# A change to a kernel

A Trainium2 kernel in raw Bass. Each change is traced through the code before it is run; then its result is given, and at the end why.

## The inputs

From the reference program:

~~~python
kernel_name = 'mk_decoder_preln_d2_seqx_r8_0bd736'
~~~

The reference program's inputs, by name, type and shape:

~~~text
x: float32 [16, 256, 128]
ctx_512: float32 [16, 64, 64]
L0_attn_in_proj_w: float32 [512, 128]
L0_attn_conv_w: float32 [256, 1, 4]
L0_attn_conv_b: float32 [256]
L0_attn_x_proj_w: float32 [40, 256]
L0_attn_dt_proj_w: float32 [256, 8]
L0_attn_dt_proj_b: float32 [256]
L0_attn_A_log: float32 [256, 16]
L0_attn_D: float32 [256]
L0_attn_out_proj_w: float32 [128, 256]
L0_attn_gate_w: float32 [8, 128]
L0_attn_w1: float32 [8, 512, 128]
L0_attn_w2: float32 [8, 128, 512]
L0_xattn_Wk: float32 [128, 128]
L0_xattn_bk: float32 [128]
L0_xattn_Wq: float32 [128, 128]
L0_xattn_bq: float32 [128]
L0_xattn_Wv: float32 [128, 128]
L0_xattn_bv: float32 [128]
L0_xattn_Wck: float32 [64, 128]
L0_xattn_bck: float32 [128]
L0_xattn_Wcq: float32 [128, 128]
L0_xattn_bcq: float32 [128]
L0_xattn_Wcv: float32 [64, 128]
L0_xattn_bcv: float32 [128]
L0_xattn_Wp: float32 [128, 128]
L0_xattn_bp: float32 [128]
L0_ffn_clip_x: float32 [1]
L0_ffn_clip_down: float32 [1]
L0_ffn_w_gate: float32 [352, 128]
L0_ffn_w_up: float32 [352, 128]
L0_ffn_w_down: float32 [128, 352]
L1_attn_w_in: float32 [128, 128]
L1_attn_w_out: float32 [128, 128]
L1_attn_w_gate: float32 [128, 128]
L1_attn_b_gate: float32 [128]
L1_attn_log_decay: float32 [64]
L1_attn_frequency: float32 [64]
L1_attn_coupling: float32 [4, 16, 16]
L1_attn_w_mlp1: float32 [512, 128]
L1_attn_b_mlp1: float32 [512]
L1_attn_w_mlp2: float32 [128, 512]
L1_attn_b_mlp2: float32 [128]
L1_attn_ln1_g: float32 [128]
L1_attn_ln1_b: float32 [128]
L1_attn_ln2_g: float32 [128]
L1_attn_ln2_b: float32 [128]
L1_xattn_ln1_g: float32 [128]
L1_xattn_ln1_b: float32 [128]
L1_xattn_ln2_g: float32 [128]
L1_xattn_ln2_b: float32 [128]
L1_xattn_a1_wq: float32 [16, 128, 32]
L1_xattn_a1_wk: float32 [16, 128, 32]
L1_xattn_a1_wv: float32 [16, 128, 32]
L1_xattn_a1_li1_w: float32 [512, 128]
L1_xattn_a1_li1_b: float32 [128]
L1_xattn_a1_lnx_g: float32 [128]
L1_xattn_a1_lnx_b: float32 [128]
L1_xattn_a1_lny_g: float32 [128]
L1_xattn_a1_lny_b: float32 [128]
L1_xattn_a1_ln3_g: float32 [128]
L1_xattn_a1_ln3_b: float32 [128]
L1_xattn_a1_li2_w: float32 [128, 512]
L1_xattn_a1_li2_b: float32 [512]
L1_xattn_a1_li3_w: float32 [512, 128]
L1_xattn_a1_li3_b: float32 [128]
L1_xattn_a2_wq: float32 [16, 128, 32]
L1_xattn_a2_wk: float32 [16, 64, 32]
L1_xattn_a2_wv: float32 [16, 64, 32]
L1_xattn_a2_li1_w: float32 [512, 128]
L1_xattn_a2_li1_b: float32 [128]
L1_xattn_a2_lnx_g: float32 [128]
L1_xattn_a2_lnx_b: float32 [128]
L1_xattn_a2_lny_g: float32 [64]
L1_xattn_a2_lny_b: float32 [64]
L1_xattn_a2_ln3_g: float32 [128]
L1_xattn_a2_ln3_b: float32 [128]
L1_xattn_a2_li2_w: float32 [128, 512]
L1_xattn_a2_li2_b: float32 [512]
L1_xattn_a2_li3_w: float32 [512, 128]
L1_xattn_a2_li3_b: float32 [128]
L1_ffn_Wr: float32 [8, 128]
L1_ffn_W1: float32 [8, 512, 128]
L1_ffn_W2: float32 [8, 128, 256]
~~~

## The kernel

This version passes the check below. Parts that the changes do not touch are left out, as marked.

~~~python
import math
from contextlib import ExitStack
import concourse.bass as bass
from concourse import mybir
F32 = mybir.dt.float32
BF16 = mybir.dt.bfloat16
I32 = mybir.dt.int32
U32 = mybir.dt.uint32
ACT = mybir.ActivationFunctionType
ALU = mybir.AluOpType
AX_X = mybir.AxisListType.X
P = 128
NB, L = 16, 256
NT = NB * L // P
# ... lines 15 to 17 left out
def wait(eng, sem, value):
    if isinstance(value, int) and value <= 0:
        return
    eng.wait_ge(sem, value)
def turns(eng, n, first=1, last=0):
    for t in range(min(first, n)):
        yield t
    if n - last > first:
        with eng.Fori(first, n - last) as t:
            yield t
    for t in range(max(first, n - last), n):
        yield t
class Steps:
# ... lines 31 to 34 left out
    def begin(self, turn):
        if isinstance(turn, int):
            if self.origin is None:
                self.base += self.n
            else:
                assert self.n == self.per_turn or self.n == 0, (self.n, self.per_turn)
                self.base = self.origin + turn * self.per_turn if not isinstance(self.turn, int) else self.base + self.n
# ... lines 42 to 50 left out
    def done(self, ins):
        self.n += 1
        ins.then_inc(self.sem, 1)
    def sync(self):
        self.eng.wait_ge(self.sem, self.base + self.n)
# ... lines 56 to 61 left out
class Scope:
# ... lines 63 to 69 left out
    def sb(self, name, shape, dt=F32):
        return self.ctx.enter_context(self.nc.sbuf_tensor(self.prefix + name, shape, dt))
    def ps(self, name, shape, dt=F32):
        return self.ctx.enter_context(self.nc.psum_tensor(self.prefix + name, shape, dt))
# ... lines 74 to 80 left out
class Norm:
# ... lines 82 to 98 left out
    def rows(self, nc, ve, st, turn, src, dst):
        if isinstance(turn, int) and turn == 0:
# ... lines 101 to 113 left out
def identity(nc, eng, ident, sem):
    eng.memset(ident, 0.0).then_inc(sem, 1)
    eng.wait_ge(sem, 1)
    eng.affine_select(out=ident, in_=ident, compare_op=ALU.not_equal, fill=1.0, base=0,
                      pattern=[[-1, ident.shape[-1]]], channel_multiplier=1).then_inc(sem, 1)
def mixture(nc, xres, ident, dram, tag, experts, chunks, glu, src=None):
    G = 4
    N = NT // G
    HK = chunks // 2 if glu else chunks
    E = experts
    with ExitStack() as ctx:
        sc = Scope(nc, ctx, tag)
# ... lines 126 to 143 left out
        hidP = [sc.ps(f"hidP{s}", [P, 2, G * P]) for s in range(2)]
        outP = [sc.ps(f"outP{s}", [P, G, C]) for s in range(2)]
        turnP = sc.ps("turnP", [P, G * P])
        gateP = sc.ps("gateP", [P, G, E])
# ... lines 148 to 176 left out
        def rows(buf, t, g):
            i = t * G + g
            return buf[:, i, :] if isinstance(i, int) else buf[:, bass.ds(i, 1), :]
        @block.vector
        def _(ve):
            st = Steps(ve, step)
            st.do(nc.vector.memset(flag[:], 0.0))
            def front(t):
                wait(ve, turned, t)
                if src is None:
                    norm.rows(nc, ve, st, t, lambda g: rows(xres, t, g), lambda g: xn[:, g, :])
                else:
                    for g in range(G):
                        st.done(nc.vector.tensor_copy(xn[:, g, :], rows(src, t, g)))
                st.sync()
                nc.vector.tensor_copy(flag[:, 0:1], xn[:, 0, 0:1]).then_inc(normed, 1)
# ... lines 193 to 216 left out
            def add(t, e):
                ve.wait_ge(expert, t * E + e + 1)
                wait(ve, added, t * E + e)
                for g in range(G):
                    ins = nc.vector.scalar_tensor_tensor(
                        out=rows(xres, t, g), in0=outP[e % 2][:, g, :].unsqueeze(1) if not isinstance(t, int) else outP[e % 2][:, g, :],
# ... lines 223 to 230 left out
            front(0)
            for t in turns(ve, N, last=1):
                st.begin(t)
                route(t)
                for e in range(E):
# ... lines 236 to 240 left out
                    if e == E // 2 and not (isinstance(t, int) and t == N - 1):
                        front(t + 1)
                add(t, E - 1)
        @block.scalar
        def _(ac):
# ... lines 246 to 250 left out
            for t in turns(ac, N, last=1):
# ... lines 252 to 264 left out
                if not (isinstance(t, int) and t == N - 1):
                    turn_in(t + 1)
        @block.tensor
        def _(pe):
            pe.wait_ge(weights, 48)
            def front(t):
                pe.wait_ge(normed, t + 1)
                wait(pe, xT_ready, t)
                for g in range(G):
                    ins = nc.tensor.transpose(turnP[:, g * P:(g + 1) * P], xn[:, g, :], ident[:])
                ins.then_inc(turned, 1)
# ... lines 276 to 289 left out
            front(0)
            for t in turns(pe, N, last=1):
# ... lines 292 to 296 left out
                for e in range(E):
# ... lines 298 to 300 left out
                    if e == E // 2 and not (isinstance(t, int) and t == N - 1):
                        front(t + 1)
# ... lines 303 to 321 left out
def mamba(nc, xres, x2, ident, dram):
    NS, GN = 16, 4
    NG = NS // GN
    TAPS = 4
    with ExitStack() as ctx:
        sc = Scope(nc, ctx, "s1_")
        win = sc.sb("win", [P, 512])
        conv = sc.sb("conv", [P, TAPS, 256])
        wtap = sc.sb("wtap", [P, TAPS, 256])
        convb = sc.sb("convb", [P, 2])
        xp_bc = sc.sb("xp_bc", [P, 2, 32])
        xp_dt = sc.sb("xp_dt", [P, 2, 8])
        dtw = sc.sb("dtw", [8, 256])
        dtb = sc.sb("dtb", [P, 2])
        alog = sc.sb("alog", [P, 2, NS])
        aneg = sc.sb("aneg", [P, 2, NS])
        dskip = sc.sb("dskip", [P, 2])
        wout = sc.sb("wout", [P, 2, C])
        sel = sc.sb("sel", [96, 32, P], BF16)
        norm = Norm(sc, "n_", TB)
        cell = sc.sb("cell", [P, 2])
        h = sc.sb("h", [P, TB, C])
        xn = [sc.sb(f"xn{s}", [P, TB, C]) for s in range(2)]
        sq = sc.sb("sq", [P, TB, C])
        ss = sc.sb("ss", [P, TB])
        rr = sc.sb("rr", [P, TB])
        xnT = sc.sb("xnT", [P, TAPS - 1 + L])
        u = [sc.sb(f"u{s}", [P, 2, L]) for s in range(2)]
        sres = [sc.sb(f"sres{s}", [P, 2, L]) for s in range(2)]
        dtT = sc.sb("dtT", [8, L])
        bc = sc.sb("bc", [32, L])
        bcr = sc.sb("bcr", [32, L])
        bcm = sc.sb("bcm", [32, L], BF16)
        bc3 = [sc.sb(f"bc3{s}", [96, L], BF16) for s in range(2)]
        pos = sc.sb("pos", [P, 2, L])
        mag = sc.sb("mag", [P, 2, L])
        em = sc.sb("em", [P, 2, L])
        lost = sc.sb("lost", [P, 2, L])
        lg = sc.sb("lg", [P, 2, L])
# ... lines 361 to 368 stand in the diff
        oss = sc.sb("oss", [P, TB])
        orr = sc.sb("orr", [P, TB])
        bcP = [sc.ps(f"bcP{s}", [P, GN, L]) for s in range(2)]
# ... lines 372 to 378 stand in the diff
                 "bc3_ready", "pool_step", "pre_ready", "mag_ready", "em_ready", "lg_ready", "pos_ready", "plus_ready",
                 "delta_ready", "du_ready", "decayed", "bc_ready", "bc_used", "scanned", "summed", "yT_ready",
                 "out_ready", "oss_ready", "orr_ready", "o_ready", "x2_ready")
        S = {n: sc.sem(n) for n in names}
        block = ctx.enter_context(nc.Block())
        def rows(buf, t):
            return buf[:, TB * t:TB * t + TB, :] if isinstance(t, int) else buf[:, bass.ds(t * TB, TB), :]
        def row(buf, t, g):
            i = t * TB + g
            return buf[:, i, :] if isinstance(i, int) else buf[:, bass.ds(i, 1), :]
        def batches(eng):
            for j in turns(eng, NB // 2, last=1):
                for s in range(2):
                    yield 2 * j + s, s, not (isinstance(j, int) and j == NB // 2 - 1 and s == 1)
        LOADED = 16 * 13
        @block.sync
        def _(sp):
            pairs = [(conv[:, k, :], dram["s1_conv"][k:k + 1, :].to_broadcast([P, 256])) for k in range(TAPS)]
            pairs += [(win[:], dram["s1_win"]), (convb[:], dram["s1_convb"]), (xp_bc[:], dram["s1_xp_bc"]),
                      (xp_dt[:], dram["s1_xp_dt"]), (dtw[:], dram["s1_dt"]), (dtb[:], dram["s1_dtb"]),
                      (alog[:], dram["s1_alog"]), (dskip[:], dram["s1_d"]), (wout[:], dram["s1_out"])]
            assert load_all(sp, S["weights"], pairs) == LOADED
        @block.gpsimd
        def _(pool):
            pool.memset(sel[:], 0.0).then_inc(S["zeroed"], 1)
            pool.memset(xnT[:, 0:TAPS - 1], 0.0).then_inc(S["zeroed"], 1)
            for c in range(2):
                pool.memset(decay[c][:, :, 0:1], 0.0).then_inc(S["zeroed"], 1)
            pool.wait_ge(S["zeroed"], 4)
            for q in range(3):
                pool.affine_select(out=sel[32 * q:32 * q + 32], in_=sel[32 * q:32 * q + 32],
                                   compare_op=ALU.not_equal, fill=1.0, base=0, pattern=[[-1, 32], [0, P]],
                                   channel_multiplier=1).then_inc(S["selected"], 1)
                pool.wait_ge(S["selected"], q + 1)
            norm.setup(pool)
            st = Steps(pool, S["pool_step"])
            st.begin(0)
            st.do(nc.gpsimd.memset(cell[:], 0.0))
            spare = cell[0:1, :]
            def front(t, s):
                norm.root(nc, pool, t)
                pool.wait_ge(S["ss_ready"], t + 1)
                st.done(nc.gpsimd.tensor_tensor(rr[:], ss[:], norm.power[:, :, 0], ALU.pow))
                st.hold(spare)
                nc.gpsimd.tensor_scalar(rr[:], rr[:], 1e12, math.sqrt(C), ALU.min, ALU.mult).then_inc(S["rr_ready"], 1)
                pool.wait_ge(S["bc_copied"], t + 1)
                wait(pool, S["bc_ready"], (t - 1) * 2 * NG)
                st.hold(spare)
                st.do(nc.gpsimd.tensor_copy(bc3[s][0:32, :], bc[:]))
                st.done(nc.gpsimd.tensor_tensor(bcr[:], bc[:], bc3[s][0:32, :], ALU.subtract))
                st.hold(spare)
                st.done(nc.gpsimd.tensor_copy(bc3[s][32:64, :], bcr[:]))
                st.hold(spare)
                st.do(nc.gpsimd.tensor_copy(bcm[:], bcr[:]))
                nc.gpsimd.tensor_tensor(bc3[s][64:96, :], bcr[:], bcm[:], ALU.subtract).then_inc(S["bc3_ready"], 1)
                pool.wait_ge(S["bc3_ready"], t + 1)
                st.hold(spare)
            def lost_part(t):
                pool.wait_ge(S["em_ready"], t + 1)
                pool.wait_ge(S["plus_ready"], t + 1)
                st.hold(spare)
# ... lines 440 to 469 stand in the diff
                st.hold(spare)
                nc.gpsimd.tensor_scalar(orr[:], orr[:], 1e12, math.sqrt(C), ALU.min, ALU.mult).then_inc(S["orr_ready"], 1)
            front(0, 0)
            lost_part(0)
            for t, s, more in batches(pool):
                st.begin(t)
                if not (isinstance(t, int) and t == 0):
# ... lines 477 to 486 stand in the diff
            ac.wait_ge(S["weights"], LOADED)
            nc.scalar.activation(aneg[:], alog[:], ACT.Exp).then_inc(S["setup"], 1)
            def front(t, s):
                ac.wait_ge(S["turned"], t + 1)
                wait(ac, S["projected"], 2 * t)
                nc.scalar.activation(xnT[:, TAPS - 1:], turnP, ACT.Copy).then_inc(S["xnT_ready"], 1)
                ac.wait_ge(S["projected"], 2 * t + 1)
                wait(ac, S["yT_ready"], t - 1)
                for c in range(2):
                    ins = nc.scalar.activation(u[s][:, c, :], xmP[:, c, :], ACT.Silu, bias=convb[:, c:c + 1])
                ins.then_inc(S["u_ready"], 1)
                ac.wait_ge(S["projected"], 2 * t + 2)
                nc.scalar.activation(sres[s][:], resP[:], ACT.Silu).then_inc(S["sres_ready"], 1)
                ac.wait_ge(S["dbl_ready"], t + 1)
                nc.scalar.activation(dtT[:], dblP[0:8, 1, :], ACT.Copy).then_inc(S["dt_copied"], 1)
                wait(ac, S["bc3_ready"], t)
                nc.scalar.activation(bc[:], dblP[0:32, 0, :], ACT.Copy).then_inc(S["bc_copied"], 1)
            def soft(t):
                ac.wait_ge(S["plus_ready"], t + 1)
                for c in range(2):
                    ins = nc.scalar.activation(mag[:, c, :], xmP[:, c, :], ACT.Abs, bias=dtb[:, c:c + 1])
                ins.then_inc(S["mag_ready"], 1)
                ac.wait_ge(S["mag_ready"], t + 1)
                wait(ac, S["pos_ready"], t)
                nc.scalar.activation(em[:], mag[:], ACT.Exp, scale=-1.0).then_inc(S["em_ready"], 1)
                ac.wait_ge(S["em_ready"], t + 1)
                nc.scalar.activation(lg[:], em[:], ACT.Ln, bias=1.0).then_inc(S["lg_ready"], 1)
            def decays(t):
                ac.wait_ge(S["delta_ready"], t + 1)
                if isinstance(t, int) and t == 0:
                    ac.wait_ge(S["setup"], 2)
                    ac.wait_ge(S["zeroed"], 4)
                for c in range(2):
                    wait(ac, S["scanned"], 2 * t + c - 1)
                    for n in range(NS):
                        ins = nc.scalar.activation(decay[c][:, n, 1:], delta[:, c, 1:], ACT.Exp, scale=aneg[:, c, n:n + 1])
                    ins.then_inc(S["decayed"], 1)
            front(0, 0)
            soft(0)
            for t, s, more in batches(ac):
                decays(t)
                if more:
                    front(t + 1, 1 - s)
                    soft(t + 1)
        @block.tensor
        def _(pe):
            pe.wait_ge(S["weights"], LOADED)
            def spread(t, s, k):
                r = t * 2 * NG + k
                wait(pe, S["bc_used"], r - 1)
                if k == 0:
                    pe.wait_ge(S["bc3_ready"], t + 1)
                for n in range(GN):
                    ins = nc.tensor.matmul(bcP[k % 2][:, n, :], sel[:, GN * k + n, :], bc3[s][:], start=True, stop=True)
                ins.then_inc(S["bc_ready"], 1)
            def front(t, s):
                pe.wait_ge(S["xn_ready"], t + 1)
                wait(pe, S["xnT_ready"], t)
                for g in range(TB):
                    ins = nc.tensor.transpose(turnP[:, g * P:(g + 1) * P], xn[s][:, g, :], ident[:])
                ins.then_inc(S["turned"], 1)
                pe.wait_ge(S["xnT_ready"], t + 1)
                wait(pe, S["delta_ready"], t)
                for c in range(2):
                    for k in range(TAPS):
                        ins = nc.tensor.matmul(xmP[:, c, :], wtap[:, k, c * P:(c + 1) * P], xnT[:, k:k + L],
                                               start=(k == 0), stop=(k == TAPS - 1))
                ins.then_inc(S["projected"], 1)
                wait(pe, S["sres_ready"], t)
                for c in range(2):
                    ins = nc.tensor.matmul(resP[:, c, :], win[:, 256 + c * P:256 + (c + 1) * P], xnT[:, TAPS - 1:],
# ... lines 558 to 569 stand in the diff
            def out(t):
                pe.wait_ge(S["yT_ready"], t + 1)
                wait(pe, S["o_ready"], t)
                for g in range(TB):
                    for c in range(2):
# ... lines 575 to 592 stand in the diff
            ve.wait_ge(S["setup"], 1)
            nc.vector.tensor_scalar(aneg[:], aneg[:], -1.0, None, ALU.mult).then_inc(S["setup"], 1)
            st = Steps(ve, S["step"])
            st.begin(0)
            for k in range(TAPS):
                ins = nc.vector.tensor_tensor(wtap[:, k, :], win[:, 0:256], conv[:, k, :], ALU.mult)
            ins.then_inc(S["setup"], 1)
            def front1(t):
                norm.rows(nc, ve, st, t, lambda g: row(xres, t, g), lambda g: h[:, g, :])
                st.sync()
                for g in range(TB):
                    ins = nc.vector.tensor_tensor_reduce(sq[:, g, :], h[:, g, :], h[:, g, :], 1.0, 0.0, ALU.mult,
                                                         ALU.add, ss[:, g:g + 1])
                    if g < TB - 1:
                        st.done(ins)
                ins.then_inc(S["ss_ready"], 1)
                ve.tensor_tensor(rows(xres, t), rows(xres, t), h[:], ALU.add)
            def front2(t, s):
                ve.wait_ge(S["rr_ready"], t + 1)
                wait(ve, S["turned"], t)
                for g in range(TB):
                    ins = nc.vector.tensor_scalar(xn[s][:, g, :], h[:, g, :], rr[:, g:g + 1], None, ALU.mult)
                ins.then_inc(S["xn_ready"], 1)
            def front3(t):
                ve.wait_ge(S["pre_ready"], t + 1)
                for c in range(2):
                    ins = nc.vector.tensor_scalar(pos[:, c, :], xmP[:, c, :], dtb[:, c:c + 1], 0.0, ALU.add, ALU.max)
                ins.then_inc(S["plus_ready"], 1)
            def front4(t, s):
                ve.wait_ge(S["lg_ready"], t + 1)
                ve.wait_ge(S["pos_ready"], t + 1)
                wait(ve, S["decayed"], 2 * t)
                nc.vector.tensor_tensor(delta[:], pos[:], lg[:], ALU.add).then_inc(S["delta_ready"], 1)
                ve.wait_ge(S["delta_ready"], t + 1)
                nc.vector.tensor_tensor(du[:], delta[:], u[s][:], ALU.mult).then_inc(S["du_ready"], 1)
            def inputs(t, g):
                r = t * 2 * NG + g
                ve.wait_ge(S["bc_ready"], r + 1)
                wait(ve, S["summed"], (t - 1) * NG + g + 1)
# ... lines 632 to 638 stand in the diff
                ins.then_inc(S["bc_used"], 1)
            def scan(t, c):
                ve.wait_ge(S["decayed"], 2 * t + c + 1)
# ... lines 642 to 655 stand in the diff
                ins.then_inc(S["bc_used"], 1)
            def gate(t, s):
                ve.wait_ge(S["summed"], t * NG + NG)
                ve.wait_ge(S["sres_ready"], t + 1)
# ... lines 660 to 666 stand in the diff
                ve.wait_ge(S["out_ready"], t + 1)
                nc.vector.tensor_tensor(o[:], outP, xn[s][:], ALU.add).then_inc(S["o_ready"], 1)
                ve.wait_ge(S["o_ready"], t + 1)
                for g in range(TB):
                    ins = nc.vector.tensor_tensor_reduce(osq[:, g, :], o[:, g, :], o[:, g, :], 1.0, 0.0, ALU.mult,
                                                         ALU.add, oss[:, g:g + 1])
                    if g < TB - 1:
                        st.done(ins)
                ins.then_inc(S["oss_ready"], 1)
            def out2(t):
                ve.wait_ge(S["orr_ready"], t + 1)
                for g in range(TB):
                    ins = nc.vector.tensor_scalar(row(x2, t, g), o[:, g, :], orr[:, g:g + 1], None, ALU.mult)
                ins.then_inc(S["x2_ready"], 1)
            front1(0)
            front2(0, 0)
            front3(0)
            front4(0, 0)
            for t, s, more in batches(ve):
                st.begin(t)
# ... lines 687 to 713 stand in the diff
    with ExitStack() as ctx:
        x2 = Scope(nc, ctx, "").sb("x2", [P, NT, C])
        mamba(nc, xres, x2, ident, dram)
        mixture(nc, xres, ident, dram, "m1_", 8, 4, False, src=x2)
def normalise(nc, tag, src, hat, affine=None, add_to=None, dst=None, twice=False):
    G = 4
    NORMS = (2 if affine else 1) + twice
    N = NT // G
    with ExitStack() as ctx:
        sc = Scope(nc, ctx, tag)
        norm = Norm(sc, "n_", G)
        gain = sc.sb("gain", [P, 2, C])
        loaded = sc.sem("loaded")
        step = sc.sem("step")
        block = ctx.enter_context(nc.Block())
        def row(buf, t, g):
            i = t * G + g
            return buf[:, i, :] if isinstance(i, int) else buf[:, bass.ds(i, 1), :]
        def rows(buf, t):
            return buf[:, G * t:G * t + G, :] if isinstance(t, int) else buf[:, bass.ds(t * G, G), :]
        @block.sync
        def _(sp):
            if affine:
                load_all(sp, loaded, [(gain[:, i, :], a.to_broadcast([P, C])) for i, a in enumerate(affine)])
        @block.gpsimd
        def _(pool):
            norm.setup(pool)
            for t in turns(pool, N):
                for n in range(NORMS):
                    norm.root(nc, pool, NORMS * t + n)
        @block.vector
        def _(ve):
# ... lines 746 to 763 left out
def mlp(nc, xres, ident, dram, tag, src, dst):
    G = 4
    N = NT // G
    W = G * P
    H = 4
    with ExitStack() as ctx:
        sc = Scope(nc, ctx, tag)
# ... lines 771 to 781 left out
        turnP = sc.ps("turnP", [P, W])
        outP = sc.ps("outP", [P, G, C])
        hidP = [sc.ps(f"hidP{s}", [P, W]) for s in range(4)]
        names = ("loaded", "ones_ready", "step", "xn_ready", "turned", "xT_ready", "hidden", "acted", "out", "out_used")
        S = {n: sc.sem(n) for n in names}
        block = ctx.enter_context(nc.Block())
        def row(buf, t, g):
            i = t * G + g
            return buf[:, i, :] if isinstance(i, int) else buf[:, bass.ds(i, 1), :]
        def rows(buf, t):
            return buf[:, G * t:G * t + G, :] if isinstance(t, int) else buf[:, bass.ds(t * G, G), :]
# ... lines 793 to 802 left out
        def last(t):
            return isinstance(t, int) and t == N - 1
# ... lines 805 to 822 left out
        def _(pe):
            pe.wait_ge(S["loaded"], 80)
            pe.wait_ge(S["ones_ready"], 1)
            def front(t):
                pe.wait_ge(S["xn_ready"], t + 1)
                wait(pe, S["xT_ready"], t)
                for g in range(G):
                    ins = nc.tensor.transpose(turnP[:, g * P:(g + 1) * P], xn[:, g, :], ident[:])
                ins.then_inc(S["turned"], 1)
            front(0)
            for t in turns(pe, N, last=1):
# ... lines 834 to 837 left out
                if not last(t):
                    front(t + 1)
# ... lines 840 to 847 left out
        def _(ve):
            st = Steps(ve, S["step"])
            def front(t):
                st.done(nc.vector.tensor_tensor(rows(dst, t), rows(dst, t), rows(src, t), ALU.add))
                wait(ve, S["turned"], t)
                norm.rows(nc, ve, st, t, lambda g: row(src, t, g), lambda g: xn[:, g, :])
                st.sync()
                nc.vector.tensor_copy(seen[:], xn[:, 0, 0:1]).then_inc(S["xn_ready"], 1)
            front(0)
            for t in turns(ve, N, last=1):
                st.begin(t)
                if not last(t):
                    front(t + 1)
                ve.wait_ge(S["out"], t + 1)
                nc.vector.tensor_tensor(rows(dst, t), rows(dst, t), outP[:], ALU.add).then_inc(S["out_used"], 1)
def attend(nc, xres, ident, dram, tag, hat, base, dst, kind, D, ln, bias, ctx_ln):
# ... lines 864 to 873 left out
    with ExitStack() as ctx:
        sc = Scope(nc, ctx, tag)
# ... lines 876 to 904 left out
        if cross:
# ... lines 906 to 909 left out
            yT = sc.sb("yT", [64, NB * KEYS])
            y = [sc.sb(f"y{s}", [64, 2, KEYS]) for s in range(2)]
        scoreP = [sc.ps(f"scoreP{i}", [P, 512]) for i in range(2)]
        probP = [sc.ps(f"probP{i}", [P, 4, P]) for i in range(2)]
        oP = sc.ps("oP", [P, 2, 512])
        itemP = [sc.ps(f"itemP{i}", [P, 512]) for i in range(2)]
        names = ["loaded", "ones_ready", "masks", "bias_ready", "ident16_ready", "cstep", "step", "pool_step", "staged", "scores",
                 "maxed", "subbed", "exped", "turned", "probT_ready", "pv", "densed", "normed", "yT_mm", "yT_ready", "chat_ready", "y_ready"]
        items = ["T", "Q0", "Q1", "K0", "K1", "V0", "V1", "O0", "O1", "L"]
        S = {n: sc.sem(n) for n in names}
# ... lines 920 to 923 left out
        def rows(buf, t):
            return buf[:, TB * t:TB * t + TB, :] if isinstance(t, int) else buf[:, bass.ds(t * TB, TB), :]
        def batches(eng):
            for j in turns(eng, NB // 2, last=1):
                for s in range(2):
                    yield 2 * j + s, s
        def last(t):
            return isinstance(t, int) and t == NB - 1
        def earlier(t, s, u, d):
            if u >= d:
                return t, s, u - d
            return None if isinstance(t, int) and t == 0 else (t - 1, 1 - s, u - d + U)
# ... lines 936 to 952 left out
        def extras(t, s, u, doing):
            for n in WHEN.get(u, []):
                if n in BACK:
                    if not (isinstance(t, int) and t == 0):
# ... lines 957 to 992 left out
        def _(ac):
            ac.wait_ge(S["loaded"], LOADED)
            if kind == "causal":
                nc.scalar.activation(ident16[:], ident[:], ACT.Copy).then_inc(S["ident16_ready"], 1)
# ... lines 997 to 999 left out
            if cross:
                for i in range(2):
                    ac.wait_ge(S["yT_mm"], i + 1)
                    kw = dict(scale=cln[:, 0:1], bias=cln[:, 1:2]) if ctx_ln else {}
                    nc.scalar.activation(yT[:, 512 * i:512 * i + 512], itemP[i][0:64, :], ACT.Identity, **kw
                                         ).then_inc(S["yT_ready"], 1)
                ac.wait_ge(S["yT_ready"], 2)
            def take(n, b, s):
# ... lines 1008 to 1011 left out
                if n == "T":
                    wait(ac, made["V0" if cross else "V1"], b)
                    if cross:
                        src = yT[:, b * KEYS:b * KEYS + KEYS] if isinstance(b, int) else yT[:, bass.ds(b * KEYS, KEYS)]
# ... lines 1016 to 1078 left out
            if cross:
                turn_out(NB - 1, 1, U - 1)
            for n in BACK:
                take(n, NB - 1, 1)
        @block.tensor
        def _(pe):
# ... lines 1085 to 1089 left out
            if cross:
                if ctx_ln:
                    pe.wait_ge(S["chat_ready"], 1)
                for i in range(2):
                    for j in range(4):
                        ins = nc.tensor.transpose(itemP[i][0:64, j * P:j * P + P], (chat if ctx_ln else craw)[:, 4 * i + j, :], ident[:])
                    ins.then_inc(S["yT_mm"], 1)
                pe.wait_ge(S["yT_ready"], 2)
            def make(n, b, s):
                P_ = itemP[SLOT[n]]
                cap = lambda x: min(x, NB) if isinstance(x, int) else x
# ... lines 1101 to 1107 left out
                if n == "T":
                    pe.wait_ge(S["staged"], b + 1)
                    for g in range(TB):
                        ins = nc.tensor.transpose(P_[:, g * P:g * P + P], hs[s][:, g, :], ident[:])
# ... lines 1112 to 1128 left out
                elif n in ("O0", "O1"):
                    pe.wait_ge(S["normed"], b + 1)
                    for c in range(OT):
                        ins = nc.tensor.transpose(P_[:, c * P:c * P + P], o[:, int(n[1]), c * P:c * P + P], ident[:])
# ... lines 1133 to 1166 left out
            def turn(t, s, u):
# ... lines 1168 to 1170 left out
                for m, a in enumerate(BLOCKS):
                    ins = nc.tensor.transpose(probP[i][:, m, :], prob[i][:, a:a + P], ident[:])
                ins.then_inc(S["turned"], 1)
            def pv(t, s, u):
# ... lines 1175 to 1187 left out
                else:
                    plan = {"causal": ((0, 0, 0), (1, 1, 0), (2, 1, 1)), "after": ((0, 0, 0), (2, 0, 1), (1, 1, 1))}[kind]
                    for n, (m, r, kt) in enumerate(plan):
                        first = n == 0 or plan[n - 1][1] != r
                        final = n == len(plan) - 1 or plan[n + 1][1] != r
                        ins = nc.tensor.matmul(oP[:, r, u * D:u * D + D], probT[i][:, m, :], v[s][:, kt, u * D:u * D + D],
                                               start=first, stop=final)
# ... lines 1195 to 1205 left out
            turn(NB - 1, 1, U - 1)
            pv(NB - 1, 1, U - 2)
            pv(NB - 1, 1, U - 1)
            for n in BACK:
                make(n, NB - 1, 1)
        @block.vector
        def _(ve):
# ... lines 1213 to 1285 left out
                nc.vector.tensor_tensor(rows(dst, b), rows(base, b), itemP[SLOT["L"]][:, 0:TB * P].rearrange("p (g c) -> p g c", g=TB),
                                        ALU.add).then_inc(used["L"], 1)
            for t, s in batches(ve):
                st.begin(t)
                for u in range(U):
# ... lines 1291 to 1294 left out
                    if u == NORM_AT[cross] and not (isinstance(t, int) and t == 0):
                        norm_out(t - 1, 1 - s)
                    extras(t, s, u, take)
            turn_out(NB - 1, 1, U - 1)
            norm_out(NB - 1, 1)
            take("L", NB - 1, 1)
# ... lines 1301 to 1316 left out
def stage2(nc, xres, ident, dram):
    with ExitStack() as ctx:
        hat = Scope(nc, ctx, "").sb("hat2", [P, NT, C])
        normalise(nc, "n2_", xres, hat)
        attend(nc, xres, ident, dram, "s2s_", hat, xres, xres, "causal", 8, False, True, False)
        attend(nc, xres, ident, dram, "s2c_", hat, xres, xres, "cross", 8, False, True, False)
# ... lines 1323 to 1325 left out
def stage3(nc, xres, ident, dram):
# ... lines 1327 to 1330 left out
    N = NT // G
# ... lines 1332 to 1334 left out
    with ExitStack() as ctx:
        sc = Scope(nc, ctx, "s3_")
# ... lines 1337 to 1367 left out
        gateP = sc.ps("gateP", [P, NC, W])
        upP = sc.ps("upP", [P, NC, W])
        turnP = [sc.ps(f"turnP{s}", [P, 2 * W], BF16) for s in range(2)]
        outP = [gateP[:, s, :] for s in range(2)]
        names = ("loaded", "filled", "flat", "step", "w_q", "w_turned", "wT", "sig_ready", "xmax_ready", "xall_ready",
                 "xq_ready", "turned", "xqT_ready", "diag_ready", "wdrow_turned", "wdrow_ready", "gate", "up", "silu_ready",
                 "hid_ready", "hmax_ready", "hall_ready", "hq_ready", "out", "out_used", "id16", "y_ready")
        S = {n: sc.sem(n) for n in names}
# ... lines 1376 to 1380 left out
        def rows(buf, t, n=G):
            return buf[:, n * t:n * t + n, :] if isinstance(t, int) else buf[:, bass.ds(t * n, n), :]
        def row(buf, t, g):
            i = t * G + g
            return buf[:, i, :] if isinstance(i, int) else buf[:, bass.ds(i, 1), :]
        def cols(ap, t):
            return ap[..., t * W:t * W + W] if isinstance(t, int) else ap[..., bass.ds(t * W, W)]
# ... lines 1388 to 1410 left out
        def _(ac):
            nc.scalar.activation(ident16[:], ident[:], ACT.Copy).then_inc(S["id16"], 1)
# ... lines 1413 to 1426 left out
            for t in turns(ac, N):
                for c, m in enumerate(MC):
                    ac.wait_ge(S["gate"], t * NC + c + 1)
# ... lines 1430 to 1433 left out
        def _(pe):
# ... lines 1435 to 1454 left out
            for t in turns(pe, N):
                for c, m in enumerate(MC):
                    wait(pe, S["silu_ready"], (t - 1) * NC + c + 1)
                    nc.tensor.matmul(gateP[0:m, c, :], wguT[:, 0, c, 0:m], cols(xqT[:], t), start=True, stop=True
                                     ).then_inc(S["gate"], 1)
# ... lines 1460 to 1471 left out
        def _(ve):
# ... lines 1473 to 1494 left out
            nc.vector.tensor_scalar(diag[:], ident[:], wscale[:, 2 * NC:], None, ALU.mult).then_inc(S["diag_ready"], 1)
# ... lines 1496 to 1558 left out
def stage4(nc, xres, ident, dram):
    K = 64
    G = 4
    N = NT // G
    W = G * P
    CH = W // K
# ... lines 1565 to 1572 left out
    with ExitStack() as ctx:
        sc = Scope(nc, ctx, "s4_")
# ... lines 1575 to 1603 left out
        gate = sc.sb("gate", [P, NT, C])
# ... lines 1605 to 1613 left out
        turnP = sc.ps("turnP", [P, W])
        hP = sc.ps("hP", [P, G, C])
        outP = sc.ps("outP", [P, G, C])
        cP = sc.ps("cP", [K, CH, 2, K])
        hidP = [sc.ps(f"hidP{s}", [P, W]) for s in range(2)]
# ... lines 1619 to 1623 left out
        S = {n: sc.sem(n) for n in names}
# ... lines 1625 to 1630 left out
        def rows(buf, t, n=G):
            return buf[:, n * t:n * t + n, :] if isinstance(t, int) else buf[:, bass.ds(t * n, n), :]
        def row(buf, t, g):
            i = t * G + g
            return buf[:, i, :] if isinstance(i, int) else buf[:, bass.ds(i, 1), :]
# ... lines 1636 to 1654 left out
        def _(pool):
# ... lines 1656 to 1674 left out
            def stage_in(t):
                wait(pool, S["cturned"], t)
                part = carr[:, t * CH:t * CH + CH, :] if isinstance(t, int) else carr[:, bass.ds(t * CH, CH), :]
                st.hold(cell)
                nc.gpsimd.tensor_copy(cs[:], part).then_inc(S["staged"], 1)
# ... lines 1680 to 1685 left out
            for t in turns(pool, N, last=1):
                st.begin(t)
                if not (isinstance(t, int) and t == N - 1):
# ... lines 1689 to 1691 left out
        def _(ac):
# ... lines 1693 to 1698 left out
            for t, s in pairs(ac):
# ... lines 1700 to 1704 left out
                dst = beta[:, t * CH:t * CH + CH, :] if isinstance(t, int) else beta[:, bass.ds(t * CH, CH), :]
# ... lines 1706 to 1708 left out
                nc.scalar.activation(rows(gate, t), hP[:], ACT.Sigmoid).then_inc(S["gate_ready"], 1)
# ... lines 1710 to 1726 left out
            for t in turns(ac, N, last=1):
# ... lines 1728 to 1732 left out
                if not (isinstance(t, int) and t == N - 1):
# ... lines 1734 to 1736 left out
        def _(pe):
# ... lines 1738 to 1744 left out
            for t, s in pairs(pe):
                pe.wait_ge(S["xn_ready"], t + 1)
                wait(pe, S["xT_ready"], t)
                for g in range(G):
                    ins = nc.tensor.transpose(turnP[:, g * P:(g + 1) * P], xn[s][:, g, :], ident[:])
# ... lines 1750 to 1752 left out
                flat = outP[:].rearrange("p g c -> p (g c)")
                for a in range(2):
                    for n in range(CH):
                        ins = nc.tensor.matmul(flat[a * K:a * K + K, n * K:n * K + K], xT[s][:, n * K:n * K + K], win[:, a, :],
# ... lines 1757 to 1777 left out
            def front1(t):
                pe.wait_ge(S["staged"], t + 1)
                wait(pe, S["cT_ready"], t)
                nc.tensor.matmul(cP[0:32, 0, 0, 0:1], ident[:, 0:32], ident[:, 0:1], start=True, stop=True)
                for n in range(CH):
                    ins = nc.tensor.transpose(cP[:, n].rearrange("k a j -> k (a j)"), cs[:, n, :], ident[:])
# ... lines 1784 to 1790 left out
            def front2(t):
                pe.wait_ge(S["n2_ready"], t + 1)
                wait(pe, S["x2T_ready"], t)
                for g in range(G):
                    ins = nc.tensor.transpose(turnP[:, g * P:(g + 1) * P], xn[0][:, g, :], ident[:])
# ... lines 1796 to 1798 left out
            for t in turns(pe, N, last=1):
                more = not (isinstance(t, int) and t == N - 1)
# ... lines 1801 to 1804 left out
                if more:
# ... lines 1806 to 1813 left out
                if more:
                    front2(t + 1)
        @block.vector
        def _(ve):
# ... lines 1818 to 1827 left out
            for part in (PI2, PI3):
                st.do(nc.vector.scalar_tensor_tensor(out=ang[:], in0=turn[:], scalar=-part, in1=ang[:], op0=ALU.mult, op1=ALU.add))
# ... lines 1830 to 1851 left out
            def front(t, s):
                ve.wait_ge(S["h_mm"], t + 1)
                rest.do(nc.vector.tensor_tensor(gh[:], hP[:], rows(gate, t), ALU.mult))
                nc.vector.tensor_tensor(x1[:], gh[:], rows(x0, t), ALU.add).then_inc(S["x1_ready"], 1)
                ve.wait_ge(S["x1_ready"], t + 1)
                rest.done(nc.vector.tensor_tensor(rows(xres, t), rows(xres, t), x1[:], ALU.add))
                wait(ve, S["n2_turned"], t)
                norm_b.rows(nc, ve, rest, t + N, lambda g: x1[:, g, :], lambda g: xn[0][:, g, :])
                rest.sync()
                nc.vector.tensor_copy(seen[:], xn[0][:, 0, 0:1]).then_inc(S["n2_ready"], 1)
            ve.wait_ge(S["gate_ready"], N)
            ve.wait_ge(S["turned"], N)
            front(0, 0)
            for t in turns(ve, N, last=1):
                rest.begin(t)
                if not (isinstance(t, int) and t == N - 1):
                    front(t + 1, 0)
# ... lines 1869 to 1894 left out
def stage5(nc, xres, ident, dram):
    with ExitStack() as ctx:
        sc = Scope(nc, ctx, "s5_")
# ... lines 1898 to 1901 left out
        attend(nc, xres, ident, dram, "s5a_", hat, x, xo, "after", 32, True, False, False)
        mlp(nc, xres, ident, dram, "s5m_", xo, x)
        normalise(nc, "n5b_", x, hat, affine=(dram["s5ln2_g"], dram["s5ln2_b"]), add_to=xres, dst=x)
        attend(nc, xres, ident, dram, "s5c_", hat, x, xo, "cross", 32, True, False, True)
        mlp(nc, xres, ident, dram, "s5n_", xo, xres)
# ... lines 1907 to 1911 left out
def stage6(nc, xres, ident, dram):
    mixture(nc, xres, ident, dram, "m6_", 8, 4, True)
def lay_out(i, np):
    laid = {"x": i["x"].reshape(NB * L, C)}
# ... lines 1916 to 1924 left out
def build(nc, dram, out):
    with ExitStack() as ctx:
        sc = Scope(nc, ctx, "")
        xres = sc.sb("xres", [P, NT, C])
        ident = sc.sb("ident", [P, P])
# ... lines 1930 to 1932 left out
        with nc.Block() as block:
# ... lines 1934 to 1938 left out
            def _(pool):
                identity(nc, pool, ident[:], ready)
        for stage in STAGES:
            stage(nc, xres, ident, dram)
# ... lines 1943 to 1947 left out
def kernel(**inputs):
# ... lines 1949 to 1958 left out
    out = nc.dram_tensor("out", (NB * L, C), F32, kind="ExternalOutput").ap()
    build(nc, dram, out)
    r = run_bass_kernel_spmd(nc, [arrays], core_ids=[0])
    return r.results[0]["out"].reshape(NB, L, C)
~~~

## The check

Each version is built for the chip and then run in the instruction-level simulator with its race detector on. The run must end, and the outputs must be finite and agree with the reference within bounds. A version can fail by a data race, a semaphore race, a deadlock, NaN or inf, wrong values, a read of memory that it has not written, or a refusal by the build. The simulator fills memory that was never written with NaN and refuses most reads of bytes that still belong to an earlier tile.

## Change 1, to the kernel above

~~~diff
--- before.py
+++ after.py
@@ -361,8 +361,7 @@
         delta = sc.sb("delta", [P, 2, L])
         du = sc.sb("du", [P, 2, L])
         decay = [sc.sb(f"decay{c}", [P, NS, L]) for c in range(2)]
-        state = [sc.sb(f"state{c}", [P, NS, L]) for c in range(2)]
-        ysum = sc.sb("ysum", [P, 2, L])
+        state = sc.sb("state", [P, 2, NS, L])
         yT = sc.sb("yT", [P, 2, L])
         o = sc.sb("o", [P, TB, C])
         osq = sc.sb("osq", [P, TB, C])
@@ -372,7 +371,8 @@
         endsP = sc.ps("endsP", [P, 2, L])
         xmP = sc.ps("xmP", [P, 2, L])
         resP = sc.ps("resP", [P, 2, L])
-        dblP = sc.ps("dblP", [P, 2, L])
+        ysumP = sc.ps("ysumP", [P, 2, L])
+        dblP = xmP
         turnP, outP = endsP[:, 0, :], endsP[:, 1, :].rearrange("p (g c) -> p g c", g=TB)
         names = ("weights", "zeroed", "selected", "setup", "step", "h_ready", "xn_ready", "ss_ready", "rr_ready", "turned",
                  "xnT_ready", "projected", "u_ready", "sres_ready", "dbl_ready", "dt_copied", "bc_copied",
@@ -440,30 +440,6 @@
                 st.do(nc.gpsimd.tensor_scalar(lost[:], em[:], 1.0, -1.0, ALU.add, ALU.add))
                 st.do(nc.gpsimd.tensor_tensor(lost[:], em[:], lost[:], ALU.subtract))
                 nc.gpsimd.tensor_tensor(pos[:], pos[:], lost[:], ALU.add).then_inc(S["pos_ready"], 1)
-            def sums(t, g):
-                pool.wait_ge(S["bc_used"], t * 2 * NG + NG + g + 1)
-                if g == 0:
-                    wait(pool, S["yT_ready"], t)
-                n = GN * g
-                for c in range(2):
-                    st.done(nc.gpsimd.tensor_tensor(state[c][:, n:n + 2, :], state[c][:, n:n + 2, :],
-                                                    state[c][:, n + 2:n + 4, :], ALU.add))
-                st.sync()
-                for c in range(2):
-                    if g == 0:
-                        ins = nc.gpsimd.tensor_tensor(ysum[:, c, :], state[c][:, n, :], state[c][:, n + 1, :], ALU.add)
-                        if c == 0:
-                            st.done(ins)
-                        else:
-                            ins.then_inc(S["summed"], 1)
-                    else:
-                        st.done(nc.gpsimd.tensor_tensor(state[c][:, n, :], state[c][:, n, :], state[c][:, n + 1, :], ALU.add))
-                if g:
-                    st.sync()
-                    wait(pool, S["summed"], t * NG + g)
-                    st.done(nc.gpsimd.tensor_tensor(ysum[:, 0, :], ysum[:, 0, :], state[0][:, n, :], ALU.add))
-                    nc.gpsimd.tensor_tensor(ysum[:, 1, :], ysum[:, 1, :], state[1][:, n, :], ALU.add).then_inc(S["summed"], 1)
-                    st.sync()
             def root_out(t):
                 pool.wait_ge(S["oss_ready"], t + 1)
                 st.done(nc.gpsimd.tensor_tensor(orr[:], oss[:], norm.power[:, :, 0], ALU.pow))
@@ -477,10 +453,8 @@
                     root_out(t - 1)
                 if more:
                     front(t + 1, 1 - s)
-                for g in range(NG):
-                    sums(t, g)
-                    if g == 1 and more:
-                        lost_part(t + 1)
+                if more:
+                    lost_part(t + 1)
             root_out(NB - 1)
         @block.scalar
         def _(ac):
@@ -558,12 +532,12 @@
                                            start=True, stop=True)
                 ins.then_inc(S["projected"], 1)
                 pe.wait_ge(S["u_ready"], t + 1)
-                wait(pe, S["bc_copied"], t)
                 for w, m, j in ((xp_dt, 8, 1), (xp_bc, 32, 0)):
                     for c in range(2):
                         ins = nc.tensor.matmul(dblP[0:m, j, :], w[:, c, :], u[s][:, c, :], start=(c == 0), stop=(c == 1))
                 ins.then_inc(S["dbl_ready"], 1)
                 pe.wait_ge(S["dt_copied"], t + 1)
+                pe.wait_ge(S["bc_copied"], t + 1)
                 for c in range(2):
                     ins = nc.tensor.matmul(xmP[:, c, :], dtw[:, c * P:(c + 1) * P], dtT[:], start=True, stop=True)
                 ins.then_inc(S["pre_ready"], 1)
@@ -575,18 +549,32 @@
                         ins = nc.tensor.matmul(outP[:, g, :], yT[:, c, g * P:(g + 1) * P], wout[:, c, :],
                                                start=(c == 0), stop=(c == 1))
                 ins.then_inc(S["out_ready"], 1)
+            def sums(t, g):
+                pe.wait_ge(S["bc_used"], t * 2 * NG + NG + g + 1)
+                if g == 0:
+                    wait(pe, S["yT_ready"], t)
+                for n in range(GN * g, GN * g + GN):
+                    ins = nc.tensor.matmul(ysumP[:], ident[:], state[:, :, n, :], start=(n == 0), stop=(n == NS - 1))
+                ins.then_inc(S["summed"], 1)
             pe.wait_ge(S["setup"], 3)
             pe.wait_ge(S["selected"], 3)
             front(0, 0)
             for t, s, more in batches(pe):
                 for k in range(NG):
                     spread(t, s, k)
-                    if k == 0 and not (isinstance(t, int) and t == 0):
+                    if isinstance(t, int) and t == 0:
+                        continue
+                    if k == 0:
+                        sums(t - 1, NG - 1)
+                    if k == 2:
                         out(t - 1)
                 if more:
                     front(t + 1, 1 - s)
                 for k in range(NG, 2 * NG):
                     spread(t, s, k)
+                    if k > NG:
+                        sums(t, k - NG - 1)
+            sums(NB - 1, NG - 1)
             out(NB - 1)
         @block.vector
         def _(ve):
@@ -632,7 +620,7 @@
                 if g == 0:
                     ve.wait_ge(S["du_ready"], t + 1)
                 for c in range(2):
-                    ins = nc.vector.tensor_tensor(state[c][:, GN * g:GN * g + GN, :], bcP[g % 2][:],
+                    ins = nc.vector.tensor_tensor(state[:, c, GN * g:GN * g + GN, :], bcP[g % 2][:],
                                                   du[:, c:c + 1, :].to_broadcast([P, GN, L]), ALU.mult)
                     if c == 0:
                         st.done(ins)
@@ -642,14 +630,15 @@
                 if c == 0:
                     ve.wait_ge(S["bc_used"], t * 2 * NG + NG)
                 flat = lambda b: b[:].rearrange("p n l -> p (n l)")
-                nc.vector.tensor_tensor_scan(flat(state[c]), flat(decay[c]), flat(state[c]), 0.0, ALU.mult, ALU.add
+                cells = state[:, c].rearrange("p n l -> p (n l)")
+                nc.vector.tensor_tensor_scan(cells, flat(decay[c]), cells, 0.0, ALU.mult, ALU.add
                                              ).then_inc(S["scanned"], 1)
             def outputs(t, g):
                 ve.wait_ge(S["bc_ready"], t * 2 * NG + NG + g + 1)
                 if g == 0:
                     ve.wait_ge(S["scanned"], 2 * t + 2)
                 for c in range(2):
-                    part = state[c][:, GN * g:GN * g + GN, :]
+                    part = state[:, c, GN * g:GN * g + GN, :]
                     ins = nc.vector.tensor_tensor(part, part, bcP[g % 2][:], ALU.mult)
                     if c == 0:
                         st.done(ins)
@@ -660,7 +649,7 @@
                 wait(ve, S["out_ready"], t)
                 for c in range(2):
                     st.done(nc.vector.scalar_tensor_tensor(out=yT[:, c, :], in0=u[s][:, c, :], scalar=dskip[:, c:c + 1],
-                                                           in1=ysum[:, c, :], op0=ALU.mult, op1=ALU.add))
+                                                           in1=ysumP[:, c, :], op0=ALU.mult, op1=ALU.add))
                 st.sync()
                 nc.vector.tensor_tensor(yT[:], yT[:], sres[s][:], ALU.mult).then_inc(S["yT_ready"], 1)
             def out1(t, s):
@@ -687,27 +676,29 @@
                 first = isinstance(t, int) and t == 0
                 inputs(t, 0)
                 if not first:
-                    out1(t - 1, 1 - s)
+                    gate(t - 1, 1 - s)
                 inputs(t, 1)
                 if more:
                     front1(t + 1)
                 inputs(t, 2)
                 if not first:
-                    out2(t - 1)
+                    out1(t - 1, 1 - s)
                 if more:
                     front2(t + 1, 1 - s)
                 inputs(t, 3)
                 scan(t, 0)
+                if not first:
+                    out2(t - 1)
                 scan(t, 1)
                 outputs(t, 0)
                 if more:
                     front3(t + 1)
                 outputs(t, 1)
                 outputs(t, 2)
-                outputs(t, 3)
                 if more:
                     front4(t + 1, 1 - s)
-                gate(t, s)
+                outputs(t, 3)
+            gate(NB - 1, 1)
             out1(NB - 1, 1)
             out2(NB - 1)
 def stage1(nc, xres, ident, dram):
~~~

### Trace

1. Hunks in order.
   - SBUF: `state[0..1]` and `ysum` go; one `state` [P,2,NS,L] replaces them.
   - PSUM: `ysumP` [P,2,L] is added and `dblP` becomes an alias of `xmP`.
   - Pool: `sums` is removed, and the batch body becomes `root_out(t-1)`, `front(t+1)`, `lost_part(t+1)`.
   - PE `front`: the early `bc_copied >= t` wait is dropped and `bc_copied >= t+1` is added before the pre matmuls.
   - PE: `sums` is added, with a new order for `sums` and `out` in the batch loop.
   - VE: `inputs`, `scan` and `outputs` are re-indexed, and `gate` reads `ysumP`.
   - VE batch order: `gate(t-1)` goes after inputs 0, `out1(t-1)` after inputs 2 (behind `front1(t+1)`), `out2(t-1)` between the scans, and `front4` before outputs 3.

2. PSUM room. `bcP` is 2 x [P,4,256] fp32, or 4 KiB each: 4 banks. `endsP`, `xmP`, `resP` and `ysumP` take 2 KiB each: 4 banks. The total is 8 of 8. SBUF shrinks by `ysum`, so no sum is needed there.

3. Does the alias `dblP = xmP` lose data? The dbl matmuls write `xmP[0:8,1]` and `xmP[0:32,0]` after `pe.wait_ge(S["u_ready"], t + 1)`, so ScalarE's Silu reads are finished. ScalarE copies both parts out, raising `dt_copied` and `bc_copied` to t+1, and PE waits for both before rewriting `xmP` with pre. The next conv matmuls, those of `front(t + 1)`, wait on `delta_ready >= t + 1`. That follows `lg_ready` (hence the Abs read) and, in vector order, the `front3` read. Groups in the bank run one after another, each closed before the next start, so cleared bits damage no open sum.

4. Could the new `bc_copied >= t+1` wait form a cycle? ScalarE's bc copy waits for `bc3_ready >= t`, which is pool `front(t-1)`. For PE `front(t+1)` that is pool `front(t)`, whose work lies one batch back. This wait adds no cycle by itself.

5. Is the new matmul legal? `nc.tensor.matmul(ysumP[:], ident[:], state[:, :, n, :], start=(n == 0), stop=(n == NS - 1))` streams [P,2,256], 512 columns, into one 2 KiB bank. The stationary operand is a 128x128 identity, so the product is the slice itself. Only n=0 starts and only n=15 stops. The bank holds no other group, and the spread, out and front matmuls in between use other banks. The sum over 16 slices matches the removed pool sum.

6. Ordering of state. `sums(t,g)` waits for `bc_used >= 8t+5+g`, the second multiply of `outputs(t,g)`; the first precedes it on VectorE's in-order queue. The overwriting `inputs(t+1,g)` waits for `summed >= 4t+g+1`, which PE supplies. `ysumP` is restarted only at `yT_ready >= t`, after the earlier gate has read it, and gate waits for `summed >= 4t+4`. Closed.

7. PE against VE at t=0. PE runs spread 0..3, `front(1)`, spread 4, spread 5, `sums(0,0)` (bc_used 5, outputs 0), spread 6 (bc_used 5), `sums(0,1)` (6), spread 7 (6), `sums(0,2)` (7). VE runs inputs 0..3 with `front1(1)` and `front2(1)` inside, both scans, outputs 0, `front3(1)`, outputs 1 and 2, `front4(1)`, outputs 3. `front4(1)` needs lg and pos of batch 1, which come from `soft(1)` and `lost_part(1)`, both fed by `front3(1)`. Nothing sticks. `out1` is skipped on VE and `root_out` is skipped on pool.

8. Start of t=1. PE issues spread(1,0) (bc_used >= 7), then `sums(0,3)` (8, outputs 3 of batch 0), so summed = 4. VE does inputs(1,0), then `gate(0,0)` passes with summed 4 and sets yT_ready = 1. inputs(1,1) follows spread(1,1). Next on VE is `front1(2)`.

9. What does `front1(2)` need? It calls `norm.rows(nc, ve, st, t, ...)`, which writes `h` from xres, and only then computes `ss`. The other half is `norm.root(nc, pool, t)`, the first call of pool's `front`, standing before `pool.wait_ge(S["ss_ready"], t + 1)`. `normalise` has the same split: its pool block does nothing in the loop except `norm.root`. The bodies of Norm are left out, so the exact wait is not printed. But a normalised row needs the root of its own statistic and rows is the only vector half, so `rows` for batch 2 must wait in its middle for pool's root of batch 2.

10. Is pool free to supply root(2) at that point? Pool's batch t=1 begins with `root_out(t - 1)`, that is `root_out(0)`, whose first line is `pool.wait_ge(S["oss_ready"], t + 1)`: oss_ready >= 1. Only afterwards comes `front(t + 1, 1 - s)`, that is `front(2, 0)`, holding root(2). So root(2) lies behind oss_ready = 1.

11. Who raises oss_ready to 1? Only `out1(0)`, on VE. Before the change it stood right after `inputs(t, 0)`, ahead of `front1(t + 1)`. Now the order is `gate(t - 1, 1 - s)`, `inputs(t, 1)`, `front1(t + 1)`, `inputs(t, 2)`, `out1(t - 1, 1 - s)`. So VE waits in `front1(2)` for root(2), pool waits in `root_out(0)` for oss_ready 1, and oss_ready 1 stands behind `front1(2)` on VE. That is a closed cycle.

12. Could anything break it? Each engine takes its own instructions in program order, and no other engine raises oss_ready. Could root(2) have been done at t=0? Of the calls that hold a root, pool's t=0 trip makes only `front(1, 1)` and the prologue `front(0, 0)`, so roots 0 and 1 exist and root 2 does not. If `rows` used an older root without waiting, it would make the wrong h, which contradicts the passing version.

13. Remaining places. PE `out(0)` at k=2 needs yT_ready 1, which gate(0) gives, so PE is not part of the cycle. `out2` between the scans needs orr_ready from `root_out`, which would be available once `out1` had run. `front4` before outputs 3 overwrites `du`, which only inputs read, and `delta` is guarded by `decayed`. No race shows ahead of the hang.

14. Weighing: memory, banks and the PE accumulation hold. The moved `out1` against pool's unchanged `root_out` then `front` order is a cycle at batch 1 on every schedule, provided `rows` waits for `root`, which the data flow requires. Forecast: the run stops in a deadlock at the second batch.

Verdict before the run: it deadlocks (chance of passing: 4 in 100).

### Result

The version deadlocked.

~~~text
DeadlockException: Deadlock detected!
simulate(): machine quiescent with 19 timeline(s) still parked — deadlock:
  core 0 I-1532: parked on SemWait { wait: SyncWait { sync_type: semaphore, id: 104, ant_name: Some("s1_n_rstd_ready"), wait_mode: sem_ge_imm, wait_value: Some(3), wait_reg: None }, receive_overhead_ns: 7 }
  core 0 I-181: parked on SemWait { wait: SyncWait { sync_type: semaphore, id: 140, ant_name: Some("s1_oss_ready"), wait_mode: sem_ge_imm, wait_value: Some(1), wait_reg: None }, receive_overhead_ns: 35 }
[cut]
~~~

## Trying a fix

Steps 10 and 11 found it: I-1532 is VectorE in `front1(2)`, wanting `s1_n_rstd_ready` 3; I-181 is pool in `root_out(0)`, wanting `s1_oss_ready` 1. The list is cut. Pool must serve `front(t + 1)` before `root_out(t - 1)`, which keeps the new vector order.

~~~diff
--- before.py
+++ after.py
@@ -450,8 +450,8 @@
             for t, s, more in batches(pool):
                 st.begin(t)
+                if more:
+                    front(t + 1, 1 - s)
                 if not (isinstance(t, int) and t == 0):
                     root_out(t - 1)
-                if more:
-                    front(t + 1, 1 - s)
                 if more:
                     lost_part(t + 1)
~~~

Pool's `front(t + 1)` needs `ss_ready`, then `bc_copied` from ScalarE and PE, which need only `front2(t + 1)` and earlier vector work. `root_out(t - 1)` then answers `out2(t - 1)`, and `lost_part` still follows it, before `front4`. The steps per turn stay equal. What may remain is a race or wrong value that the early hang hid, in the PE sums or the shared bank; the waits printed there appear closed. Chance of passing: 87 in 100.

The patched version passed the check.

The run confirms the reordering: with `front(t + 1, 1 - s)` ahead of `root_out(t - 1)` the check passes, though the patched version was not run on a chip. It cures the cycle and keeps the moved `out1`, the alias and the PE sums. `root_out` now also stands behind the wait on `bc_copied` and the `bc3` split inside `front`. Moving `out1(t - 1, 1 - s)` back ahead of `front1(t + 1)` on VectorE would open this cycle too, but it would take back a part of the new vector order; that version was not run.

## Why change 1 failed

The rule, from the code: a wait must not stand ahead, on its own engine, of the work that leads to its increment, also when the path runs through another engine. Before the change `out1(t - 1, 1 - s)` stood ahead of `front1(t + 1)`, so `root_out` was released first. The hang page of the Trainium skill counts unsatisfiable waits as a cause of hangs, so a chip would hang too.

The trace in hindsight. The forecast was right, and steps 9 to 11 decided it. Steps 9 and 12 rested on the left-out Norm bodies; they inferred the wait from the data flow, and the message's semaphore name and value now support it. The doubt whether `rows` might use an older root is closed. The PSUM count of 8 banks, the `bc_used` values 5 to 8 and `summed` 4 recount correctly. The `dblP` alias and the PE sums of steps 3, 5 and 6 stand in the patched version, which passed.

To carry over. When a call with a cross-engine handshake is moved past another on one queue, list the handshakes in order on both engines and check that no wait stands ahead of work that the partner engine must see before it can answer that wait, including waits hidden in helpers such as `norm.rows` and `norm.root`. The two orders may differ where no such cycle arises.
